# A change to a kernel

A Trainium2 kernel in raw Bass. Each change is traced through the code before it is run; then its result is given, and at the end why.

## The inputs

From the reference program:

~~~python
kernel_name = 'mk_gnn_preln_d1_gnn_r8_851e41'
_drawn_inputs = setup_inputs
def setup_inputs(seed: int=0):
    np.random.seed(seed)
    _w = jnp.asarray
    def _rec_inputs():
        import jax
        import jax.numpy as jnp
        _gk = jax.random.key(seed)
        x = -0.000202 + 1 * jax.random.normal(jax.random.fold_in(_gk, 1), (12500, 128), jnp.float32)
        src = jax.random.randint(jax.random.fold_in(_gk, 2), (200000,), 0, 12500, jnp.int32)
        dst = jnp.minimum((12500 * jax.random.uniform(jax.random.fold_in(_gk, 3), (200000,)) ** 2.0).astype(jnp.int32), 99999)
        _o = jnp.argsort(dst, stable=True)
        src = src[_o]
        dst = dst[_o]
        edge_attr_64 = 0.000155561 + 1.00019 * jax.random.normal(jax.random.fold_in(_gk, 11), (200000, 64), jnp.float32)
        return (x, src, dst, edge_attr_64)
    x, src, dst, edge_attr_64 = _rec_inputs()
    def _L0_gnn_setup():
        import jax, jax.numpy as jnp
        import numpy as np
        N_NODES, N_EDGES = (6250, 75000)
        NODE_DIM, EDGE_DIM = (128, 64)
        H, HD = (4, 32)
        key = jax.random.key(seed)
        k = jax.random.split(key, 6)
        node_features = jax.random.normal(k[0], (N_NODES, NODE_DIM), jnp.float32)
        edge_indices = jax.random.randint(k[1], (2, N_EDGES), 0, N_NODES, jnp.int32)
        edge_features = jax.random.normal(k[2], (N_EDGES, EDGE_DIM), jnp.float32)
        W_node = jax.random.normal(k[3], (H * HD, NODE_DIM), jnp.float32) / np.sqrt(NODE_DIM).astype(np.float32)
        W_edge = jax.random.normal(k[4], (H * HD, EDGE_DIM), jnp.float32) / np.sqrt(EDGE_DIM).astype(np.float32)
        a = jax.random.normal(k[5], (H, 3 * HD), jnp.float32)
        return {'node_features': node_features, 'edge_indices': edge_indices, 'edge_features': edge_features, 'W_node': W_node, 'W_edge': W_edge, 'a': a}
    _L0_gnn_all = _L0_gnn_setup()
    _L0_gnn_in = {k: v for k, v in _L0_gnn_all.items() if k in ('W_node', 'W_edge', 'a')}
    del _L0_gnn_all
    return {'x': x, 'src': src, 'dst': dst, 'edge_attr_64': edge_attr_64, 'L0_gnn_W_node': _L0_gnn_in['W_node'], 'L0_gnn_W_edge': _L0_gnn_in['W_edge'], 'L0_gnn_a': _L0_gnn_in['a']}
def setup_inputs(seed=0):
    import zlib
    import numpy as np
    out = dict(_drawn_inputs(seed))
    spreads = {}
    factors = {}
    for name, (base, spread) in spreads.items():
        noise = np.random.default_rng([zlib.crc32(name.encode()), seed]).standard_normal(out[name].shape)
        drawn = base * np.exp(spread * noise) if base else spread * noise
        out[name] = jnp.asarray(drawn.astype(out[name].dtype))
    for name, factor in factors.items():
        out[name] = (out[name] * factor).astype(out[name].dtype)
    return out
~~~

## The kernel

This version passes the check below. Parts that the changes do not touch are left out, as marked.

~~~python
import concourse.bass as bass
from concourse import mybir
from contextlib import ExitStack
N_NODES, N_EDGES, NODE_DIM, EDGE_DIM = 12500, 200000, 128, 64
HEADS, HD = 4, 32
P = 128
N_BLOCKS = -(-N_NODES // P)
N_TILES = -(-N_EDGES // P)
TB = -(-(N_TILES + N_BLOCKS - 1) // P)
NS = TB * P
G = 32
GS = G // 2
NG = NS // G
HG = HEADS * G
C = 32
NTG = -(-N_TILES // G)
AHEAD = 6
NCH = TB
LAST = GS - (NS - (N_TILES + N_BLOCKS - 1))
CG = P // G
ROW = NODE_DIM + HEADS
# ... lines 22 to 30 left out
N_NODE_GROUPS = N_BLOCKS // NODE_GROUP
EPS = 1e-5
def gat_kernel(nc, x, tiles, tile_ends, ea, w_node, w_edge, a, out):
# ... lines 34 to 37 left out
    ds = bass.ds
    table = nc.dram_tensor("node_table", [N_BLOCKS * P, ROW], f32, kind="Internal").ap()
    edge_rows = nc.dram_tensor("edge_scores", [NTG * G, HEADS * P], f32, kind="Internal").ap()
    flags = nc.dram_tensor("chunk_flags", [2, NG, P], f32, kind="Internal").ap()
    ctx = ExitStack()
    with ctx:
# ... lines 44 to 49 left out
        acc = sb("acc", [P, (N_BLOCKS + 1) * ACC], f32)
        acc_b = acc[:, :].rearrange("p (b c) -> p b c", c=ACC)
        gath = sb("gath", [P, 2, G, ROW], f32)
        vals = sb("vals", [P, GS, ACC], f32)
        onehot_b = sb("onehot_b", [P, 2, G, P], bf16)
        onehot = sb("onehot", [P, 3, 3, P], f32)
        onehot_t = sb("onehot_t", [P, GS, P], bf16)
        eattr = sb("eattr", [P, 2, 4, 4 * P], f32)
        edge_out = sb("edge_out", [G, 2, 4 * P], f32)
        edge_s = sb("edge_s", [P, 2, HEADS, P], f32)
        sel = sb("sel", [P, NCH, 2 * P], bf16)
        sel_f = sb("sel_f", [P, 2, P], f32)
        edge_t = sb("edge_t", [P, 2, HEADS, P], f32)
        src_i = sb("src_i", [P, NS], i32)
        rel_s = sb("rel_s", [P, NS], bf16)
        last_s = sb("last_s", [P, NS], bf16)
        block_1h = sb("block_1h", [P, NS], bf16)
        first_ind = sb("first_ind", [P, NG], f32)
        block_row = sb("block_row", [1, NS], i32)
        flag_row = sb("flag_row", [HEADS, 2, 2, P + 1], f32)
        ident = sb("ident", [P, P], f32)
        ident_b = sb("ident_b", [P, P], bf16)
        iota = sb("iota", [P, 2 * P], f32)
        pcol = sb("pcol", [P, 1], f32)
        ones = sb("ones", [HEADS, P], f32)
        w_proj = sb("w_proj", [P, NODE_DIM + 2 * HEADS], f32)
        w_eatt = sb("w_eatt", [P, 4, G], f32)
        a_mat = sb("a_mat", [P, 3 * HEADS], f32)
        wn = sb("wn", [P, NODE_DIM], f32)
        we2 = sb("we2", [P, 2, EDGE_DIM], f32)
        tgt = sb("tgt", [P, N_BLOCKS, HEADS], f32)
        tgt_parts = sb("tgt_parts", [P, 3, N_BLOCKS, HEADS], bf16)
        tgt_t = sb("tgt_t", [P, 3 * HEADS, P], bf16)
        tgt_slot = sb("tgt_slot", [P, 3 * HEADS, G], bf16)
        te, zs, z, arg_t, arg, enm, m = (sb(n, [P, HG], f32) for n in ("te", "zs", "z", "arg_t", "arg", "enm", "m"))
        keys, keys_t = (sb(n, [P, C], bf16) for n in ("keys", "keys_t"))
        first_eq, last_eq = (sb(n, [P, C], f32) for n in ("first_eq", "last_eq"))
        same = sb("same", [P, HG + 1], f32)
        rmax, rm1, mx, from_first, from_last = (sb(n, [P, HG], f32) for n in ("rmax", "rm1", "mx", "from_first", "from_last"))
        ends = sb("ends", [P, 2, C], f32)
        ends_t, ends_back, cols = (sb(n, [P, 2 * C], f32) for n in ("ends_t", "ends_back", "cols"))
        chunk_max, chunk_out = (sb(n, [HEADS, 2 * (P + 1)], f32) for n in ("chunk_max", "chunk_out"))
        fcont, mfwd, mbase = (sb(n, [HEADS, P + 1], f32) for n in ("fcont", "mfwd", "mbase"))
        drop = sb("drop", [HEADS, 1], f32)
        drop_diag = sb("drop_diag", [HEADS, HEADS], f32)
        alpha = sb("alpha", [P, HEADS], f32)
        bank = [pb(f"bank{i}", [P, 512]) for i in range(6)]
        ps_oht = pb("ps_oht", [P, GS, P], bf16)
        def v3(t, cols):
            return t.rearrange("p (a c) -> p a c", c=cols)
        gath_flat = gath[:, :, :, :].rearrange("p a s r -> p (a s r)")
        oh_flat = onehot_b[:, :, :, :].rearrange("p a s r -> p (a s r)").bitcast(f32)
        ea_flat = eattr[:, :, :, :].rearrange("p a s r -> p (a s r)")
        of_flat = onehot[:, :, :, :].rearrange("p a s r -> p (a s r)")
# ... lines 104 to 109 stand in the diff
                return stage.enter_context(nc.semaphore(name))
            def ssb(name, shape, dt):
                return stage.enter_context(nc.sbuf_tensor(name, shape, dt))
            W = NODE_GROUP
            WP = NODE_DIM + 2 * HEADS
            WD = W * NODE_DIM
            xg, hn = ([gath_flat[:, n * WD:(n + 1) * WD].rearrange("p (w d) -> p w d", w=W) for n in ns] for ns in (range(XBUF), range(XBUF, XBUF + 2)))
            hn_t = [gath_flat[:, n * WD:(n + 1) * WD] for n in (XBUF + 2, XBUF + 3)]
            rows = oh_flat[:, 0:2 * W * WP].rearrange("p (q w r) -> p q w r", q=2, w=W)
            tres = oh_flat[:, 2 * W * WP:2 * W * WP + 2 * N_BLOCKS * HEADS].rearrange("p (a b) -> p a b", a=2)
            bn = ssb("bn", [P, DEEP, W, 6], f32)
            mv = ssb("mv", [P, DEEP, W, 2], f32)
            st = ssb("st", [P, 2, DEEP, W], f32)
            std, rstd = (st[:, i, :, :] for i in range(2))
            eps, warm = ssb("eps", [P, 1], f32), ssb("warm", [P, 1], f32)
            node_names = "bn mv std rstd hn_pool hn_dve hn_t_ps hn_t h_ps rows tgt".split()
            n_ = {n: ssem("node_" + n) for n in node_names}
            s_x, s_rows = [ssem(f"x_loaded{q}") for q in range(XBUF)], [ssem(f"rows_stored{q}") for q in range(2)]
            x_g = x.rearrange("p (g n) -> g p n", n=WD)
            tab_g = table.rearrange("(g i p) d -> g p i d", i=W, p=P)
            h_bank = [bank[2][:, 0:3 * WP], bank[3][:, 0:3 * WP], bank[4][:, 0:WP]]
            def home(t, first, words):
                return t[:, first:first + words]
            def tile_form(t, first):
                return home(t, first, NS // 2).bitcast(bf16).rearrange("p (c x) -> p c x", c=TB)
            ot_flat = onehot_t[:, :, :].rearrange("p s c -> p (s c)").bitcast(f32)
            in_gath, in_oh = (XBUF + 4) * WD, 2 * W * WP + 2 * N_BLOCKS * HEADS
            in_acc = TB * TROW + 2 * P + 1
            tile_words = home(acc, 0, TB * TROW)
            tile_rows = tile_words.bitcast(i32).rearrange("p (c x) -> p c x", c=TB)
            tile_bytes = tile_words.bitcast(u8).rearrange("p (c x b) -> p c x b", c=TB, b=4)
            src_lo, src_hi = tile_form(vals_flat, 0), tile_form(vals_flat, NS // 2)
            dst_lo, dst_hi = tile_form(gath_flat, in_gath), tile_form(oh_flat, in_oh)
            last_tile, diag = tile_form(of_flat, 0), tile_form(ot_flat, 0)
            tri = home(gath_flat, in_gath + NS // 2, P // 2).bitcast(bf16)
            step1 = home(gath_flat, in_gath + NS // 2 + P // 2, 2 * P)
            i_iota, i_pcol = (home(acc, TB * TROW + a, n).bitcast(i32) for a, n in ((0, 2 * P), (2 * P, 1)))
            ones_b, less_b = ssb("ones_b", [P, P], bf16), ssb("less_b", [P, P], bf16)
            ends_i = ssb("ends_i", [P, 2, TB], i32)
            ends_f = ssb("ends_f", [P, 2, TB], f32)
            t13 = ssb("t13", [P, 10, TB], f32)
            span, real, cnt, tot, before, end, slot_block, block, same_block, unit = (t13[:, i, :] for i in range(10))
            carry = ssb("carry", [P, TB + 1], f32)
            cnt_b = ssb("cnt_b", [P, TB], bf16)
            NC = 11
            tile_cols = ssb("tile_cols", [P, 2, TB, NC], bf16)
            slot_cols = ssb("slot_cols", [P, TB, NC], f32)
            chunk_flags = ssb("flag_cols", [P, 2, TB, 4], f32)
            flag_rows = edge_t[0:2 * TB, 0, :, :].rearrange("r h e -> r (h e)").rearrange("r (s x) -> r s x", x=4)
# ... lines 159 to 176 left out
            with nc.Block() as block_:
# ... lines 178 to 183 left out
                        sp.dma_start(xg[g % XBUF].rearrange("p w d -> p (w d)"), x_g[g, :, :]).then_inc(s_x[g % XBUF], 16)
                    def store(g):
                        sp.wait_ge(n_["rows"], g + 1)
                        sp.dma_start(tab_g[g, :, :, :], rows[:, g % 2, :, 0:ROW]).then_inc(s_rows[g % 2], 16)
                    load(0)
                    sp.dma_start(ends_i[:, :, :], tile_ends).then_inc(s_ends, 16)
                    for g in range(1, XBUF):
                        load(g)
                    sp.dma_start(tile_rows.rearrange("p c x -> p (c x)"), tiles).then_inc(s_tiles, 16)
                    for g in range(N_NODE_GROUPS):
                        if g + XBUF < N_NODE_GROUPS:
                            load(g + XBUF)
                        if g + XBUF == N_NODE_GROUPS:
                            for t in range(2):
                                sp.dma_start(eattr[:, t, :, :].rearrange("p c n -> p (c n)"), ea[t * P:(t + 1) * P, :]).then_inc(s_ea[t], 16)
                        store(g)
                    sp.wait_ge(s_slots_out, JOBS.index(("flags", 0)) + 1)
                    sp.dma_start(flags.rearrange("e (c q) n -> (e c) (q n)", q=CG), flag_rows[:, :, :].rearrange("r s x -> r (s x)")).then_inc(s_flags_out, 16)
                    for q in range(2):
                        sp.wait_ge(s_rows[q], 16 * (N_NODE_GROUPS // 2))
                    sp.wait_ge(s_flags_out, 16)
                @block_.gpsimd
                def _(pool):
                    def normalise(g):
                        pool.wait_ge(n_["rstd"], g + 1)
                        if g >= 2:
                            pool.wait_ge(n_["hn_t_ps"], g - 1)
                        for w in range(ON_DVE, W):
                            last = pool.tensor_scalar(hn[g % 2][:, w, :], xg[g % XBUF][:, w, :], mv[:, g % DEEP, w, 0:1], rstd[:, g % DEEP, w:w + 1],
                                                      ALU.subtract, ALU.mult)
                        last.then_inc(n_["hn_pool"], 1)
                    pool.iota(i_iota, pattern=[[1, 2 * P]], base=0, channel_multiplier=0).then_inc(s_iota, 1)
                    pool.iota(i_pcol, pattern=[[1, 1]], base=0, channel_multiplier=1).then_inc(s_iota, 1)
                    pool.memset(ident[:, :], 0.0).then_inc(s_id0, 1)
                    pool.wait_ge(s_id0, 1)
                    pool.affine_select(out=ident[:, :], in_=ident[:, :], compare_op=ALU.not_equal, fill=1.0,
                                       base=0, pattern=[[-1, P]], channel_multiplier=1).then_inc(s_id, 1)
                    pool.memset(w_eatt[:, :, :], 0.0).then_inc(s_set, 1)
                    small = [ones, same, flag_row, chunk_max, chunk_out, fcont, ends, ends_back]
                    cuts = [in_acc + (acc.shape[1] - in_acc) * n // 5 for n in range(6)]
                    for g in range(1, N_NODE_GROUPS):
                        normalise(g)
                        if g >= 2 and small:
                            t = small.pop()
                            pool.memset(t.ap(), 1.0 if t is ones else 0.0).then_inc(s_set, 1)
                        if 3 <= g < 8:
                            pool.memset(acc[:, cuts[g - 3]:cuts[g - 2]], 0.0).then_inc(s_set, 1)
                    pool.wait_ge(n_["hn_t_ps"], N_NODE_GROUPS)
                    for q in range(2):
                        pool.wait_ge(s_rows[q], 16 * (N_NODE_GROUPS // 2))
                    pool.wait_ge(s_slots_out, 1)
                    for j in range(FRONT):
                        nc.gpsimd.indirect_dma_start(
                            out=gath[:, 0, j, :], out_offset=None, in_=table,
                            in_offset=bass.IndirectOffsetOnAxis(ap=src_i[:, j:j + 1], axis=0)).then_inc(s_g[0], 16)
                    pool.wait_ge(s_set, 14)
                @block_.vector
                def _(dve):
                    V = nc.vector
                    step = [0]
                    def link(ins):
                        step[0] += 1
                        ins.then_inc(s_dve, 1)
                        dve.wait_ge(s_dve, step[0])
                    def stats(g):
                        q = g % DEEP
                        if g > DEEP:
                            dve.wait_ge(n_["hn_pool"], g - DEEP)
                        if g >= DEEP:
                            dve.wait_ge(n_["hn_dve"], g - DEEP + 1)
                        dve.wait_ge(s_x[g % XBUF], 16 * (g // XBUF + 1))
                        for w in range(W):
                            V.bn_stats(bn[:, q, w, :], xg[g % XBUF][:, w, :]).then_inc(n_["bn"], 1)
                        dve.wait_ge(n_["bn"], W * (g + 1))
                        for w in range(W):
                            V.bn_aggr(mv[:, q, w, :], bn[:, q, w, :]).then_inc(n_["mv"], 1)
                    def root(g):
                        dve.wait_ge(n_["std"], g + 1)
                        V.reciprocal(rstd[:, g % DEEP, :], std[:, g % DEEP, :]).then_inc(n_["rstd"], 1)
                    def normalise(g):
                        dve.wait_ge(n_["rstd"], g + 1)
                        if g >= 2:
                            dve.wait_ge(n_["hn_t_ps"], g - 1)
                        for w in range(ON_DVE if g else W):
                            last = V.tensor_scalar(hn[g % 2][:, w, :], xg[g % XBUF][:, w, :], mv[:, g % DEEP, w, 0:1], rstd[:, g % DEEP, w:w + 1],
                                                   ALU.subtract, ALU.mult)
                        last.then_inc(n_["hn_dve"], 1)
                    def keep_tgt(g):
                        dve.wait_ge(n_["rows"], g + 1)
                        V.tensor_copy(tgt[:, g * W:(g + 1) * W, :], rows[:, g % 2, :, ROW:WP]).then_inc(n_["tgt"], 1)
                    def slot_matrix(k):
                        link(V.tensor_scalar(step1, iota[:, :], before[:, k:k + 1], None, ALU.is_ge))
                        V.scalar_tensor_tensor(out=sel[:, k, :], in0=iota[:, :], scalar=end[:, k:k + 1],
                                               in1=step1, op0=ALU.is_lt, op1=ALU.mult).then_inc(s_sel, 1)
                        dve.wait_ge(s_sel, k + 1)
                    V.memset(a_mat[:, :], 0.0).then_inc(s_amat0, 1)
                    V.memset(eps[:, :], EPS).then_inc(s_eps, 1)
                    V.memset(tile_cols[:, :, :, :], 1.0)
                    V.memset(unit, 1.0)
                    V.memset(carry[:, :], 0.0)
                    V.memset(less_b[:, :], -float(P))
                    V.memset(ones_b[:, :], 1.0)
                    stats(0)
                    dve.wait_ge(s_iota, 2)
                    V.tensor_copy(iota[:, :], i_iota)
# ... lines 289 to 297 left out
                    link(V.tensor_scalar(real, bmin, float(N_BLOCKS), None, ALU.is_lt))
# ... lines 299 to 309 left out
                    link(V.tensor_tensor(end, before, cnt, ALU.add))
# ... lines 311 to 338 left out
                    link(V.tensor_scalar(block, span, float(N_BLOCKS), None, ALU.min))
# ... lines 340 to 367 left out
                    V.tensor_scalar(first_ind[:, :], b5[:, 0:NG], pcol[:, 0:1], None, ALU.is_equal).then_inc(s_fi, 1)
                @block_.scalar
                def _(act):
# ... lines 371 to 398 left out
                    def bytes_of(lo, hi, first):
                        act.wait_ge(s_tiles, 16)
                        S.copy(lo, tile_bytes[:, :, first:first + P, 0]).then_inc(s_parts, 1)
                        S.mul(hi, tile_bytes[:, :, first:first + P, 1], 256.0).then_inc(s_parts, 1)
                    SLOT_HOME = {"src": src_i, "last": last_s, "rel": rel_s}
# ... lines 404 to 447 left out
                def _(pe):
# ... lines 449 to 534 left out
                    T.matmul(b5[:, 0:NG], ones_b[0:1, :], rel_s[0:1, 0:NS:G], start=True, stop=True).then_inc(s_first, 1)
        OW = 2 * NODE_GROUP
        N_OUT = N_BLOCKS // OW
        ADDED = 3
        FLAT = OW * NODE_DIM
        row_half = G * ROW
# ... lines 541 to 546 left out
        COPY_AT = [NG - 12 + 2 * n for n in range(ADDED)]
# ... lines 548 to 550 left out
        ps_edge = SLOT_BANK[0:G, :]
        ps_turned = SLOT_BANK[:, :].rearrange("p (h s) -> p h s", h=HEADS)
        ps_tgt_slot = SLOT_BANK[:, 0:3 * HEADS * G]
        ps_iota, ps_ex, ps_att, ps_fmax = (WORK_BANK[:, n * P:(n + 1) * P] for n in range(4))
        with ExitStack() as stage:
# ... lines 556 to 564 left out
            class Group:
                def __init__(self, n):
                    self.n = n
                    self.use, self.r = n // 2, n % 2
                    self.first = n == 0
                def __add__(self, d):
                    return Group(self.n + d)
            BATCHES = [list(range(t, min(t + 3, GS))) for t in range(0, GS, 3)]
            NB = len(BATCHES)
            ENDS = [b[-1] + 1 for b in BATCHES]
            def done_slots(g, a, b):
                return g.n * G + a * GS + (ENDS[b] if b >= 0 else ENDS[b] - GS)
            def iterations(eng, start, body, finish):
                start(Group(0))
                for n in range(NG):
                    body(Group(n), n > 0, n + 1 < NG, n + 2 < NG)
                finish(Group(NG - 1))
            with nc.Block() as block:
                @block.sync
                def _(sp):
                    def load_flags(g):
                        if g.n >= 2:
                            sp.wait_ge(s["cfirst"], g.n - 1)
                        sp.dma_start(flag_row[:, g.r, :, 0:P], flags.rearrange("e g x -> g e x")[ds(g.n, 1), :, :].broadcast_to((HEADS, 2, P))).then_inc(s_fl[g.r], 16)
                    def load_edges(t):
                        if t >= 2:
                            sp.wait_ge(s["edge_ps"], t - 1)
                        sp.dma_start(eattr[:, t % 2, :, :].rearrange("p c n -> p (c n)"), ea[t * P:(t + 1) * P, :]).then_inc(s_ea[t % 2], 16)
                    def store_edges(t):
                        sp.wait_ge(s["edge_out"], t + 1)
                        rows = edge_rows[t * G:(t + 1) * G, :].rearrange("(i j) (h e) -> (j h) i e", j=8, h=HEADS)
                        sp.dma_start(rows, edge_out[:, t % 2, :].rearrange("p (i e) -> p i e", e=P)).then_inc(s_er[t % 2], 16)
                    def load_edge_rows(c):
                        t = min(CG * (c + 1), NTG) - 1
                        for done in (t, t - 1):
                            sp.wait_ge(s_er[done % 2], 16 * (done // 2 + 1))
                        if c:
                            sp.wait_ge(s["edge_turned"], c)
                        n = min(P, NTG * G - c * P)
                        sp.dma_start(edge_s[0:n, c % 2, :, :].rearrange("p h e -> p (h e)"), edge_rows[c * P:c * P + n, :]).then_inc(s_et, 16)
                    def start(g):
                        for t in range(AHEAD):
                            store_edges(t)
                            load_edges(t + 2)
                            if t + 1 == CG:
                                load_edge_rows(0)
                    def body(g, prev, nxt, second):
                        load_flags(g)
                        if (g.n + 2) % CG == 0 and (g.n + 2) // CG < NCH:
                            load_edge_rows((g.n + 2) // CG)
                        t = g.n + AHEAD
                        if t < NTG:
                            store_edges(t)
                        if t + 2 < NTG:
                            load_edges(t + 2)
                        if g.n in COPY_AT:
                            n = COPY_AT.index(g.n)
                            sp.dma_start(out_g[n, :, :], x_out[n, :, :]).then_inc(s_copied, 16)
                        if g.n == NG - 3:
                            sp.wait_ge(s["edge_ps"], NTG)
                            for n in range(ADDED, ADDED + 2):
                                sp.dma_start(x_again[n], x_out[n, :, :]).then_inc(s_again[n], 16)
                    def finish(g):
                        sp.wait_ge(s["vals"], 2 * g.n)
                        for n in range(ADDED + 2, N_OUT):
                            sp.dma_start(x_again[n], x_out[n, :, :]).then_inc(s_again[n], 16)
                    iterations(sp, start, body, finish)
                @block.gpsimd
                def _(pool):
# ... lines 634 to 645 stand in the diff
                    iterations(pool, lambda g: None, body, lambda g: None)
                @block.tensor
                def _(pe):
                    T = nc.tensor
                    def slot_targets(g):
                        if not g.first:
                            pe.wait_ge(s["tgt_slot"], g.n)
                            pe.wait_ge(s["edge_out"], min(g.n + AHEAD - 1, NTG))
                            pe.wait_ge(s["edge_t"], max(g.n - 2, 0) // CG + 1)
                        else:
                            pe.wait_ge(s["tgt_t"], 1)
                            pe.wait_ge(s["edge_out"], 2)
                        for c in range(3 * HEADS):
                            last = T.matmul(ps_tgt_slot[:, c * G:(c + 1) * G], tgt_t[0:N_BLOCKS, c, :],
                                            block_1h[0:N_BLOCKS, ds(g.n * G, G)], start=True, stop=True)
                        last.then_inc(s["tgt_slot_ps"], 1)
                    def edge_scores(t, targets_copied, turned_copied):
                        if targets_copied:
                            pe.wait_ge(s["tgt_slot"], targets_copied)
                        if turned_copied:
                            pe.wait_ge(s["edge_t"], turned_copied)
                        if t:
                            pe.wait_ge(s["edge_out"], t)
                        pe.wait_ge(s_ea[t % 2], 16 * (t // 2 + 1))
                        for c in range(4):
                            last = T.matmul(ps_edge, w_eatt[:, c, :], eattr[:, t % 2, c, :], start=(c == 0), stop=(c == 3))
                        last.then_inc(s["edge_ps"], 1)
                    def turn_edges(c, targets_copied):
                        pe.wait_ge(s["tgt_slot"], targets_copied)
                        pe.wait_ge(s["edge_out"], min(CG * c + AHEAD, NTG) if c else AHEAD - 2)
                        pe.wait_ge(s_et, 16 * (c + 1))
                        pe.wait_ge(s["sel_cast"], c + 1)
                        for h in range(HEADS):
                            for k in range(max(c - 1, 0), c + 1):
                                last = T.matmul(ps_turned[:, h, :], edge_s[:, k % 2, h, :], sel_f[:, k - c + 1, :], start=(k == max(c - 1, 0)), stop=(k == c))
                        last.then_inc(s["edge_turned"], 1)
                    def onehot_transposes(g, a):
                        pe.wait_ge(s["onehot"], g.n * 2 + a + 1)
                        if not (g.first and a == 0):
                            pe.wait_ge(s["oht"], g.n * 2 + a)
                        for j in range(GS):
                            last = T.transpose(ps_oht[:, j, :], onehot_b[:, g.r, a * GS + j, :], ident_b[:, :])
                        last.then_inc(s["oht_ps"], 1)
                    def target_parts(g, a):
                        pe.wait_ge(s["oht"], g.n * 2 + a + 1)
                        if a == 0:
                            pe.wait_ge(s["tgt_slot"], g.n + 1)
                            if not g.first:
                                pe.wait_ge(s["te"], g.n)
                            if g.n >= 2:
                                pe.wait_ge(s["alpha"], g.n - 1)
                        for j in range(GS):
                            slot = a * GS + j
                            last = T.matmul(ps_te[:, 3 * HEADS * slot:3 * HEADS * (slot + 1)], onehot_t[:, j, :], tgt_slot[:, :, slot],
# ... lines 700 to 705 left out
                    def sums(g, a, batches):
                        for b in batches:
# ... lines 708 to 710 left out
                            if not (g.first and a == 0 and b < 3):
# ... lines 712 to 716 left out
                    def start(g):
                        for c in range(3 * HEADS):
                            last = T.transpose(ps_oht[0:N_BLOCKS, c, :], tgt_parts[:, c // HEADS, :, c % HEADS], ident_b[:, :])
# ... lines 720 to 733 left out
                    def body(g, prev, nxt, second):
# ... lines 735 to 752 left out
                        if nxt and (g.n + 1) % CG == 0:
                            turn_edges((g.n + 1) // CG, min(g.n + 3, NG))
                        sums(g, 0, range(3, NB))
                    iterations(pe, start, body, lambda g: sums(g, 1, range(LAST // 3)))
                @block.scalar
                def _(act):
# ... lines 759 to 780 left out
                    def casts(g, a, batches):
                        if 0 in batches:
                            act.wait_ge(s["onehot"], g.n * 2 + a + 1)
                        for b in batches:
                            if not (g.first and a == 0 and b < 3):
                                act.wait_ge(s["sum_ps"], g.n * (2 * NB) + (a * NB + b - 2))
                            j, w = BATCHES[b][0], len(BATCHES[b])
                            S.copy(onehot[:, b % 3, 0:w, :], onehot_b[:, g.r, a * GS + j:a * GS + j + w, :]).then_inc(s["cast"], 1)
                    def exponentials(g):
# ... lines 790 to 792 left out
                        if not g.first:
                            act.wait_ge(s["vals"], 2 * g.n)
                        S.activation(enm[:, :], m[:, :], ACT.Exp, scale=-1.0).then_inc(s["enm"], 1)
                    def rescale_factor(g):
                        act.wait_ge(s["drop_ps"], g.n + 1)
                        if not g.first:
# ... lines 799 to 811 left out
                            edge_scores_out(t)
                        targets_out(g + 1)
                    def body(g, prev, nxt, second):
                        if prev:
                            casts(g + -1, 1, range(3))
                        if nxt:
                            onehot_out(g + 1, 0)
                        if g.n + AHEAD < NTG:
                            edge_scores_out(g.n + AHEAD)
                        if prev:
                            casts(g + -1, 1, range(3, NB))
                        exponentials(g)
                        casts(g, 0, range(3))
                        rescale_factor(g)
                        if nxt and (g.n + 2) % CG == 0 and (g.n + 2) // CG < NCH:
                            cast_sel((g.n + 2) // CG)
                        if nxt:
                            onehot_out(g + 1, 1)
                        if second:
                            targets_out(g + 2)
                        if nxt and (g.n + 1) % CG == 0:
                            turned_out((g.n + 1) // CG)
                        casts(g, 0, range(3, NB))
                    iterations(act, start, body, lambda g: casts(g, 1, range(LAST // 3)))
                @block.vector
                def _(dve):
                    V = nc.vector
                    def by_head(t, inner):
                        return t.rearrange("p (h e) -> p h e", e=inner)
                    def slots(g):
                        return ds(g.n * G, G)
                    def make_onehot(g, a):
                        if g.first and a == 0:
                            dve.wait_ge(s["iota"], 1)
                        V.tensor_tensor(onehot_b[:, g.r, a * GS:(a + 1) * GS, :], ps_iota.unsqueeze(1).broadcast_to((P, GS, P)),
                                        rel_s[:, ds(g.n * G + a * GS, GS)].unsqueeze(2).broadcast_to((P, GS, P)),
                                        ALU.is_equal).then_inc(s["onehot"], 1)
                    def key_flags(g):
                        V.tensor_copy(keys[:, :], rel_s[:, slots(g)]).then_inc(s["keys"], 1)
                        dve.wait_ge(s["keys"], g.n + 1)
                        V.transpose(keys_t[:, :], keys[:, :]).then_inc(s["keys_t"], 1)
                        dve.wait_ge(s["keys_t"], g.n + 1)
                        V.tensor_tensor(by_head(same[:, 0:P], C)[:, :, 1:C], keys_t[:, 1:C].unsqueeze(1).broadcast_to((P, HEADS, C - 1)),
                                        keys_t[:, 0:C - 1].unsqueeze(1).broadcast_to((P, HEADS, C - 1)), ALU.is_equal).then_inc(s["same"], 1)
                        V.tensor_tensor(first_eq[:, :], keys_t[:, :], keys_t[:, 0:1].broadcast_to((P, C)), ALU.is_equal).then_inc(s["first_eq"], 1)
                        V.tensor_tensor(last_eq[:, :], keys_t[:, :], keys_t[:, C - 1:C].broadcast_to((P, C)), ALU.is_equal).then_inc(s["last_eq"], 1)
                    def scores(g):
                        dve.wait_ge(s["scores_ps"], g.n + 1)
                        V.tensor_reduce(te[:, :].rearrange("p (h s) -> p h s", h=HEADS), ps_te.rearrange("p (s q h) -> p h s q", q=3, h=HEADS),
                                        X, ALU.add).then_inc(s["te"], 1)
                        dve.wait_ge(s["te"], g.n + 1)
                        for a in range(2):
                            dve.wait_ge(s_g[2 * g.r + a], g.use * (16 * GS) + 16 * (GS if a == 0 or g.n + 1 < NG else LAST))
                        V.tensor_tensor(zs[:, :].rearrange("p (h s) -> p h s", h=HEADS), gath[:, g.r, :, NODE_DIM:ROW].rearrange("p s h -> p h s"),
                                        te[:, :].rearrange("p (h s) -> p h s", h=HEADS), ALU.add).then_inc(s["zs"], 1)
                        dve.wait_ge(s["zs"], g.n + 1)
                        dve.wait_ge(s["edge_t"], g.n // CG + 1)
                        V.tensor_tensor(z[:, :].rearrange("p (h s) -> p h s", h=HEADS), zs[:, :].rearrange("p (h s) -> p h s", h=HEADS),
                                        edge_t[:, g.n // CG % 2, :, g.n % CG * G:(g.n % CG + 1) * G], ALU.add).then_inc(s["z"], 1)
                        dve.wait_ge(s["z"], g.n + 1)
                        V.scalar_tensor_tensor(out=zs[:, :], in0=z[:, :], scalar=0.2, in1=z[:, :], op0=ALU.mult, op1=ALU.max).then_inc(s["lrelu"], 1)
                        dve.wait_ge(s["lrelu"], g.n + 1)
                        V.transpose(ps_att, zs[:, :]).then_inc(s["att"], 1)
                    def run_maxima(g):
                        dve.wait_ge(s["att"], g.n + 1)
                        dve.wait_ge(s["same"], g.n + 1)
                        V.tensor_tensor_scan(ps_fmax, same[:, 0:P], ps_att, 0.0, ALU.mult, ALU.max).then_inc(s["fwd"], 1)
                        dve.wait_ge(s["fwd"], g.n + 1)
                        V.tensor_tensor_scan(rmax[:, ::-1], same[:, P:0:-1], ps_fmax[:, ::-1], 0.0, ALU.mult, ALU.max).then_inc(s["rmax"], 1)
                    def chunk_ends(g):
                        dve.wait_ge(s["rmax"], g.n + 1)
                        V.tensor_copy(ends[:, :, 0:HEADS], by_head(rmax[:, :], C)[:, :, 0:C:C - 1].rearrange("p h e -> p e h")).then_inc(s["ends"], 1)
                        dve.wait_ge(s["ends"], g.n + 1)
                        V.transpose(ends_t[:, :], ends[:, :, :].rearrange("p e c -> p (e c)")).then_inc(s["ends_t"], 1)
                        dve.wait_ge(s["ends_t"], g.n + 1)
                        if not g.first:
                            dve.wait_ge(s["carry"], g.n)
                        for q in range(4):
                            V.tensor_copy(chunk_max[:, :].rearrange("p (e x) -> p e x", e=2)[:, :, q:q + 4 * C - 3:4],
                                          ends_t[q * C:q * C + HEADS, :].rearrange("p (e c) -> p e c", e=2)).then_inc(s["ends_row"], 1)
                    def chunk_chain(g):
                        dve.wait_ge(s["ends_row"], g.n * 4 + 4)
                        dve.wait_ge(s_fl[g.r], (g.use + 1) * 16)
                        flag = flag_row[:, g.r, :, :].rearrange("p e x -> p (e x)")
                        V.tensor_tensor(fcont[:, 0:P], chunk_max[:, 0:P], flag[:, 0:P], ALU.mult).then_inc(s["fcont"], 1)
                        V.tensor_tensor_scan(mfwd[:, :], flag[:, P:2 * P + 1], chunk_max[:, P:2 * P + 1], 0.0, ALU.mult, ALU.max).then_inc(s["mfwd"], 1)
                        dve.wait_ge(s["mfwd"], g.n + 1)
                        dve.wait_ge(s["fcont"], g.n + 1)
                        V.tensor_tensor(mbase[:, :], mfwd[:, :], fcont[:, :], ALU.max).then_inc(s["mbase"], 1)
                        dve.wait_ge(s["mbase"], g.n + 1)
                        V.tensor_tensor_scan(chunk_out[:, 2 * P:P - 1:-1], flag[:, 2 * P + 1:P:-1], mbase[:, ::-1], 0.0,
                                             ALU.mult, ALU.max).then_inc(s["mrun"], 1)
                        dve.wait_ge(s["mrun"], g.n + 1)
                        V.tensor_tensor(chunk_out[:, 0:P], chunk_out[:, P:2 * P], flag[:, 0:P], ALU.mult).then_inc(s["cfirst"], 1)
                        V.tensor_tensor(drop[:, :], chunk_max[:, P:P + 1], chunk_out[:, P:P + 1], ALU.subtract).then_inc(s["drop"], 1)
                    def chunk_back(g):
                        dve.wait_ge(s["cfirst"], g.n + 1)
                        for q in range(4):
                            V.tensor_copy(ends_back[q * C:q * C + HEADS, :].rearrange("p (e c) -> p e c", e=2),
                                          chunk_out[:, :].rearrange("p (e x) -> p e x", e=2)[:, :, q:q + 4 * C - 3:4]).then_inc(s["ends_back"], 1)
                        dve.wait_ge(s["ends_back"], g.n * 4 + 4)
                        V.transpose(cols[:, :], ends_back[:, :]).then_inc(s["cols"], 1)
                    def drop_and_carry(g):
                        dve.wait_ge(s["drop"], g.n + 1)
                        if not g.first:
# ... lines 917 to 919 left out
                    def maxima(g):
# ... lines 921 to 934 left out
                        if not g.first:
# ... lines 936 to 938 left out
                    def half_of(t, a):
                        return t.rearrange("p (h s) -> p s h", h=HEADS)[:, a * GS:(a + 1) * GS, :]
                    def weighted_rows(g, a):
                        dve.wait_ge(s["ex"], g.n + 1)
                        if not (g.first and a == 0):
                            dve.wait_ge(s["sum_ps"], g.n * (2 * NB) + a * NB)
                        V.tensor_tensor(vh[:, :, :, 0:HD], gath[:, g.r, a * GS:(a + 1) * GS, 0:NODE_DIM].rearrange("p s (h c) -> p s h c", h=HEADS),
                                        half_of(ps_ex, a).unsqueeze(3).broadcast_to((P, GS, HEADS, HD)), ALU.mult).then_inc(s["vals_h"], 1)
                        V.tensor_copy(vh[:, :, :, HD], half_of(ps_ex, a)).then_inc(s["vals_ex"], 1)
                        dve.wait_ge(s["enm"], g.n + 1)
                        V.tensor_tensor(vh[:, :, :, HD + 1], half_of(enm[:, :], a),
                                        last_s[:, ds(g.n * G + a * GS, GS)].unsqueeze(2).broadcast_to((P, GS, HEADS)), ALU.mult).then_inc(s["vals"], 1)
                    def load_blocks(g, a):
                        blocks = []
                        for part in range(GS // 8):
                            _, b = nc.values_load_multi_w_load_instructions(
                                block_row[:, ds(g.n * G + a * GS + 8 * part, 8)], engines=[mybir.EngineType.DVE], min_val=0,
                                max_val=N_BLOCKS, skip_runtime_bounds_check_because="clamped to N_BLOCKS in stage 1")
# ... lines 957 to 960 left out
                    def rescale(g, blocks):
                        dve.wait_ge(s["alpha"], g.n + 1)
                        if not g.first:
                            dve.wait_ge(s["added"], g.n * G)
                        a_h = block_acc(blocks[0])[:, 0:HEADS * HC].rearrange("p (h c) -> p h c", h=HEADS)
                        V.tensor_tensor(a_h, a_h, alpha[:, :].unsqueeze(2).broadcast_to((P, HEADS, HC)), ALU.mult).then_inc(s["scaled"], 1)
                    def adds(g, a, count=GS):
# ... lines 968 to 970 left out
                        for j in range(count):
                            if a == 0 and j == 0:
                                dve.wait_ge(s["scaled"], g.n + 1)
                            else:
                                dve.wait_ge(s["added"], g.n * G + (a * GS + j))
# ... lines 976 to 979 left out
                    def start(g):
                        dve.wait_ge(s["tgt_ps"], 1)
                        V.tensor_copy(tgt_t[0:N_BLOCKS, :, :], ps_oht[0:N_BLOCKS, 0:3 * HEADS, :]).then_inc(s["tgt_t"], 1)
# ... lines 983 to 1006 left out
                    iterations(dve, start, body, lambda g: adds(g, 1, LAST))
        with ExitStack() as stage:
# ... lines 1009 to 1012 left out
            y_flat = oh_flat[:, G * P // 2:G * P // 2 + FLAT]
            den, inv = (vals_flat[:, n * 512:n * 512 + N_BLOCKS * HEADS] for n in range(2))
# ... lines 1015 to 1017 left out
            LAST_PART = range((N_OUT - 1) * OW, N_BLOCKS)
            a_all = acc_b[:, 0:N_BLOCKS, 0:HEADS * HC].rearrange("p b (h c) -> p b h c", h=HEADS)
            with nc.Block() as block:
# ... lines 1021 to 1045 left out
                def _(dve):
                    V = nc.vector
                    others = y_flat[:, 0:N_BLOCKS]
                    V.tensor_scalar(others, acc_b[:, 0:N_BLOCKS, HEADS * HC], -1.0, float(N_EDGES), ALU.mult, ALU.add).then_inc(s_e, 1)
                    dve.wait_ge(s_e, 1)
                    V.tensor_tensor(inv3, a_all[:, :, :, HD + 1], others.unsqueeze(2).broadcast_to((P, N_BLOCKS, HEADS)), ALU.mult).then_inc(s_e, 1)
# ... lines 1052 to 1076 left out
def kernel(**inputs):
# ... lines 1078 to 1080 left out
    x = np.zeros((N_BLOCKS * P, NODE_DIM), np.float32)
    x[:N_NODES] = inputs["x"]
    x = np.ascontiguousarray(x.reshape(N_BLOCKS, P, NODE_DIM).transpose(1, 0, 2)).reshape(P, N_BLOCKS * NODE_DIM)
    tile = np.arange(N_TILES) * P
    src = np.zeros((N_TILES * P,), np.int32)
    src[:N_EDGES] = inputs["src"]
    dst = np.full((N_TILES * P + 2,), PAD_DST, np.int32)
    dst[1:N_EDGES + 1] = inputs["dst"]
    tiles = np.concatenate([src.reshape(N_TILES, P), dst[tile[:, None] + np.arange(P + 2)]], axis=1)
    tiles = np.concatenate([tiles, np.full((NS - N_TILES, TROW), PAD_DST, np.int32)])
    tiles[N_TILES:, :P] = 0
    tiles = np.ascontiguousarray(tiles.reshape(TB, P, TROW).transpose(1, 0, 2)).reshape(P, TB * TROW)
    ends = np.full((2, NS), PAD_DST, np.int32)
    ends[0, :N_TILES] = dst[tile + 1]
    ends[1, :N_TILES] = dst[np.minimum(tile + P, N_EDGES)]
    ends = np.ascontiguousarray(ends.reshape(2, TB, P).transpose(2, 0, 1))
    ea = np.zeros((NTG * G * P, EDGE_DIM), np.float32)
    ea[:N_EDGES] = inputs["edge_attr_64"]
    ea = np.ascontiguousarray(ea.reshape(NTG, 4, 4, 2, P, EDGE_DIM).transpose(0, 3, 5, 2, 1, 4)).reshape(NTG * P, EDGE_DIM * G)
# ... lines 1100 to 1105 left out
    out = nc.dram_tensor("out_dram", (P, N_BLOCKS * NODE_DIM), mybir.dt.float32, kind="ExternalOutput").ap()
    gat_kernel(nc, *args, out)
    r = run_bass_kernel_spmd(nc, [arrays], core_ids=[0])
    return r.results[0]["out_dram"].reshape(P, N_BLOCKS, NODE_DIM).transpose(1, 0, 2).reshape(N_BLOCKS * P, NODE_DIM)[:N_NODES]
~~~

## The check

Each version is built for the chip and then run in the instruction-level simulator with its race detector on. The run must end, and the outputs must be finite and agree with the reference within bounds. A version can fail by a data race, a semaphore race, a deadlock, NaN or inf, wrong values, a read of memory that it has not written, or a refusal by the build. The simulator fills memory that was never written with NaN and refuses most reads of bytes that still belong to an earlier tile.

## Change 1, to the kernel above

~~~diff
--- before.py
+++ after.py
@@ -104,6 +104,7 @@
         vals_flat = vals[:, :, :].rearrange("p s c -> p (s c)")
         s_ea = [sem(f"eattr_loaded{q}") for q in range(2)]
         s_g = [sem(f"rows_gathered{q}") for q in range(4)]
+        OPEN = 4
         FRONT = 12
         with ExitStack() as stage:
             def ssem(name):
@@ -634,12 +635,23 @@
                     def keep_step(g, a, j):
                         if g.n >= 2 and j == GS // 2:
                             pool.wait_ge(s["added"], (g.n - 2) * G + (GS if a == 0 else GS + GS // 2))
+                    def landed(g, a, count):
+                        pool.wait_ge(s_g[2 * g.r + a], 16 * (GS * g.use + count))
+                    def few_under_way(g, a, j):
+                        if j >= OPEN:
+                            landed(g, a, j - OPEN + 1)
+                        elif a == 1:
+                            landed(g, 0, GS + j - OPEN + 1)
+                        elif not g.first:
+                            landed(g + -1, 1, GS + j - OPEN + 1)
                     def body(g, prev, nxt, second):
                         for a in range(2):
                             if g.n >= 2:
                                 pool.wait_ge(s["vals"], g.n * 2 + a - 3)
                             for j in range(FRONT if g.first and a == 0 else 0, GS if nxt or a == 0 else LAST):
                                 keep_step(g, a, j)
+                                if j % 2 == 0:
+                                    few_under_way(g, a, j)
                                 nc.gpsimd.indirect_dma_start(
                                     out=gath[:, g.r, a * GS + j, :], out_offset=None, in_=table,
                                     in_offset=bass.IndirectOffsetOnAxis(ap=src_i[:, g.n * G + a * GS + j:g.n * G + a * GS + j + 1], axis=0)).then_inc(s_g[2 * g.r + a], 16)
~~~

### Trace

1. Hunks in order.
 - Hunk 1 adds the constant `OPEN = 4`; no memory.
 - Hunk 2 adds `landed` and `few_under_way` on the GpSimd queue: new waits on the four `s_g` semaphores.
 - The same hunk calls `few_under_way(g, a, j)` at even `j`, between `keep_step` and the gather. No buffer, shape, index or increment changes.

2. Constants. N_TILES = 1563 and N_BLOCKS = 98, so N_TILES + N_BLOCKS - 1 = 1660, TB = 13, NS = 1664, NG = 52, GS = 16, and LAST = 16 - 4 = 12. `use = n // 2` and `r = n % 2`. Each half-group owns `s_g[2*r+a]`, and each gather adds 16. A full half adds 256 per use, which agrees with the vector engine's `g.use * (16 * GS) + 16 * GS`.

3. Can a new wait ask for more than has been issued? First trip: group 0, a = 0 starts at j = 12, since `FRONT` gathers were issued in stage 1. `landed(0, 0, 9)` waits for 144 with 192 issued. At j = 14 it waits for 176 with 224 issued. For a = 1, j = 0, it waits for 16*13 = 208 on `s_g[0]` with 256 issued; j = 2 waits for 240; j = 4 waits for 16 on `s_g[1]` with 64 issued.
 Middle trip, group 21 (use 10, r 1): a = 0, j = 0 goes to group 20, a = 1, `s_g[1]`, value 16*(160+13) = 2768 with 2816 issued.
 Last, group 51, a = 1: j = 10 waits for 16*(400+7) = 6512 on `s_g[3]` with 16*410 = 6560 issued. Group 50's second half is full, because `nxt` is true there.
 Every value is reachable from gathers already issued.

4. Can these waits close a cycle with `vals` or `added`? A gather, once issued, needs nothing further from another engine, and the new waits depend only on earlier gathers. The vector engine waits on gathers that precede the blocked one or come later in the same queue. No cycle appears in the printed lines. For `few_under_way`, the `not g.first` test also keeps `g + -1` off group -1.

5. Does the data ordering change? The overwrite of `gath[:, g.r, ...]` is still held by `s["vals"]`, and the reader still waits for the full half. Group g+2 reuses a semaphore only after `vals` for that half, which follows the full-count wait. So the count is settled at each multiple of 256, and the new waits do not weaken the gather buffer's protection.

6. Is each new wait met by one definite set of increments? Take group 0, a = 0, j = 12. Twelve gathers are issued back to back, each with `.then_inc(s_g[0], 16)`, with no wait between them. Then the queue waits for `s_g[0] >= 144`. Nine full gathers are meant, namely slots 0 to 8, but gathers 9, 10 and 11 are under way too and increment the same semaphore.
 The Trainium skill's DMA page says a transfer's 16 increments come from engines that finish independently, and that with two DMAs in flight on one semaphore a wait for the earlier one can pass on the later one's early completions. It asks for one semaphore per in-flight slot. Issue from one queue does not order the completions.
 Thus 144 can be reached with gather 8 partly outstanding and part of 9 to 11 counted: different increments can meet the wait.

7. Does the pattern recur? Group 0, a = 1, j = 6: `landed(0, 1, 3)` waits for 48 on `s_g[1]` with slots 0 to 5 issued, total 96. Slots 3, 4 and 5 may supply part of the 48. At a = 1, j = 0, the 208 on `s_g[0]` may be met by slots 13 to 15. Every new wait has this form: the count is always three short of what is issued on that semaphore, and nothing holds those three back.

8. Do the printed older DMA waits also have this form? The vector wait takes the total of a half: all 16 gathers, with no later one issued on that semaphore. `load_edge_rows` waits on the last and second-last store, on alternating semaphores, at the full count. `s_et` has one load under way, since `edge_turned` holds the next. Those are determinate; the new intermediate waits are not.

9. Could harmless use excuse it? The wait only throttles, and no read relies on slot 8 alone having landed, so values stay correct in every order. The ambiguity lies in the semaphore itself, which the check counts as a fault regardless of data. What remains uncertain is whether the detector treats gathers from one GpSimd queue as completing in order; the skill denies that order.

10. Weighing: no deadlock, no wrong values, no data race and no new operand. The one fault is the intermediate wait on a semaphore shared by several gathers in flight, first met at group 0, a = 0, j = 12 (144 of 192). The forecast is a semaphore race at that wait.

Verdict before the run: it fails with a semaphore race (chance of passing: 21 in 100).

### Result

The version failed with a semaphore race.

~~~text
SemaphoreRace: Pool (I-1887) waits for semaphore $102 rows_gathered0 >= 208, which can be met by Pool (I-1874) (incremented it to 208) and also by Pool (I-1884) (incremented it to 256): on hardware the wait may pass after either.
~~~

## Trying a fix

Step 7 found it: at group 0, `a` = 1, `j` = 0, slot 12 (I-1874) brings `rows_gathered0` to 208, while unwaited slot 15 (I-1884) brings 256. Each throttle wait must count every gather issued on its semaphore; waiting once per `OPEN` gathers keeps the cap without new semaphores.

~~~diff
--- before.py
+++ after.py
@@ -639,10 +639,10 @@
                         pool.wait_ge(s_g[2 * g.r + a], 16 * (GS * g.use + count))
                     def few_under_way(g, a, j):
-                        if j >= OPEN:
-                            landed(g, a, j - OPEN + 1)
+                        if j:
+                            landed(g, a, j)
                         elif a == 1:
-                            landed(g, 0, GS + j - OPEN + 1)
+                            landed(g, 0, GS)
                         elif not g.first:
-                            landed(g + -1, 1, GS + j - OPEN + 1)
+                            landed(g + -1, 1, GS)
                     def body(g, prev, nxt, second):
                         for a in range(2):
@@ -651,5 +651,5 @@
                             for j in range(FRONT if g.first and a == 0 else 0, GS if nxt or a == 0 else LAST):
                                 keep_step(g, a, j)
-                                if j % 2 == 0:
+                                if j % OPEN == 0:
                                     few_under_way(g, a, j)
                                 nc.gpsimd.indirect_dma_start(
~~~

Each wait now equals the total issued on its semaphore: 192 at `j` = 12, 256 before the second half, then 64, 128 and 192 on `s_g[1]`. Later increments are issued behind the wait. At most four gathers are under way after the first wait. The last half waits at 0, 4 and 8, all reachable, and buffers and increments are untouched. The remaining risk is a second race that the first one hid. Chance of passing: 94 in 100.

The patched version passed the check.

The run confirms that the waits at full issued counts are race-free in the simulator (not run on a chip). The fault is gone, but with more order than needed: every new wait drains the gathers to none, where the change's counts were meant to leave up to three open. "must count every gather issued" is too strong: an uncounted increment held back until the counted ones land is safe too. "keeps the cap" is inexact: by its counts the change allowed five, and the patch allows four.

## Why change 1 failed

The rule is the checker's: a DMA increment that a wait does not count, and that is not already settled for the waiting engine, has to be ordered after that wait or after the counted increments. Before the change, `scores` waited for every gather of a half, and `vals` held back the semaphore's reuse.

By the code a chip's data would not suffer: `few_under_way` only throttles, so an early pass merely leaves more gathers under way (not run on a chip).

The trace in hindsight. The forecast was right. Step 6 decided it by the rule, and step 7 named the reported wait: "the 208 on `s_g[0]` may be met by slots 13 to 15".

Step 10 is false in "first met at group 0, a = 0, j = 12 (144 of 192)": the message names 208, with 256 issued. Likely the twelve front gathers, 192, were already settled when stage 2 began, which also satisfies 176. If so, step 6's example at 144, with gathers 9 to 11 still under way, does not hold either, though its rule does, and step 7's "Every new wait has this form" is too wide by the waits at 144 and 176.

Step 7 is false in "always three short": at `a == 1`, `j == 2` the wait is 240 of 256, one short. Step 8's "all 16 gathers" is 12 for the last group's second half (`LAST`).

Step 9's doubt about Pool gathers is settled as far as such a wait goes: the checker does not take the increments of gathers in flight on one semaphore as ordered.

To carry over. When a change adds a wait that leaves some DMA increments of its semaphore uncounted, check that each of these is already settled for the waiting engine, or is ordered after the wait or after the increments that it counts; one for which none of these holds can meet the wait, even when the wait only throttles.
